# Ordering of the input-gate weight load at the end of the last attention phase, ahead of the GRU input-projection block

A Trainium2 kernel in raw Bass, reviewed for correctness before it was run.

## The reference

~~~python
import numpy as np
import jax
import jax.numpy as jnp
def _softmax(x, axis=-1):
    return jax.nn.softmax(x, axis=axis)
def _gelu(x):
    return jax.nn.gelu(x, approximate=True)
def _silu(x):
    return jax.nn.silu(x)
def _sigmoid(x):
    return jax.nn.sigmoid(x)
def _layernorm(x, axis=-1, eps=1e-05):
    m = jnp.mean(x, axis=axis, keepdims=True)
    v = jnp.var(x, axis=axis, keepdims=True)
    return (x - m) / jnp.sqrt(v + eps)
def _scatter_add(tgt, idx, src, axis=0):
    return tgt.at[idx].add(src)
def _segment_sum(src, seg, n):
    return jax.ops.segment_sum(src, seg, n)
kernel_name = 'mk_cond_resid_d4_seqx_r4_20ee24'
def setup_inputs(seed: int=0):
    np.random.seed(seed)
    _w = jnp.asarray
    def _rec_inputs():
        import jax
        import jax.numpy as jnp
        _rk = jax.random.key(seed)
        x = -0.0003929 + 0.9999 * jax.random.normal(jax.random.fold_in(_rk, 1), (4, 512, 512), jnp.float32)
        _lenS = 512 - jax.random.randint(jax.random.fold_in(_rk, 7), (4,), 0, max(1, 512 // 4) + 1, jnp.int32)
        _lenS2 = 512 - jax.random.randint(jax.random.fold_in(_rk, 8), (4,), 0, max(1, 512 // 4) + 1, jnp.int32)
        cond_2048 = 0.00782532 + 1.00527 * jax.random.normal(jax.random.fold_in(_rk, 11), (4, 512), jnp.float32)
        return (x, cond_2048)
    x, cond_2048 = _rec_inputs()
    def _L0_cond_setup():
        import jax, jax.numpy as jnp
        import numpy as np
        HEADS = 16
        EPS = 1e-06
        def _rms_norm(x, g):
            xf = x.astype(jnp.float32)
            y = xf * jax.lax.rsqrt(jnp.mean(xf * xf, axis=-1, keepdims=True) + EPS)
            return y.astype(x.dtype) * g
        key = jax.random.key(seed)
        ks = jax.random.split(key, 6)
        b, n, dim, emb_dim = (4, 512, 512, 512)
        d_head = dim // HEADS
        return {'x': jax.random.normal(ks[0], (b, n, dim), jnp.float32), 'emb': jax.random.normal(ks[1], (b, 1, emb_dim), jnp.float32), 'W_emb': jax.random.normal(ks[2], (emb_dim, 2 * dim), jnp.float32) * emb_dim ** (-0.5), 'b_emb': jnp.zeros((2 * dim,), jnp.float32), 'g_norm': jnp.ones((dim,), jnp.float32), 'W_qkv': jax.random.normal(ks[3], (dim, 3 * dim), jnp.float32) * dim ** (-0.5), 'g_q': jnp.ones((d_head,), jnp.float32), 'g_k': jnp.ones((d_head,), jnp.float32), 'W_out': jax.random.normal(ks[4], (dim, dim), jnp.float32) * dim ** (-0.5)}
    _L0_cond_all = _L0_cond_setup()
    _L0_cond_in = {k: v for k, v in _L0_cond_all.items() if k in ('W_emb', 'b_emb', 'g_norm', 'W_qkv', 'g_q', 'g_k', 'W_out')}
    del _L0_cond_all
    def _L1_cond_setup():
        import jax, jax.numpy as jnp
        import numpy as np
        B, T, D = (16, 128, 512)
        key = jax.random.key(seed)
        k0, k1, k2, k3 = jax.random.split(key, 4)
        scale = 1.0 / np.sqrt(D)
        return {'initial_state': jax.random.normal(k0, (B, D), jnp.float32), 'inputs': jax.random.normal(k1, (B, T, D), jnp.float32), 'W_ih': jax.random.normal(k2, (D, 3 * D), jnp.float32) * scale, 'W_hh': jax.random.normal(k3, (D, 3 * D), jnp.float32) * scale, 'b_ih': jnp.zeros((3 * D,), jnp.float32), 'b_hh': jnp.zeros((3 * D,), jnp.float32)}
    _L1_cond_all = _L1_cond_setup()
    _L1_cond_in = {k: v for k, v in _L1_cond_all.items() if k in ('W_ih', 'W_hh', 'b_ih', 'b_hh')}
    del _L1_cond_all
    def _L2_cond_setup():
        import jax, jax.numpy as jnp
        import numpy as np
        key = jax.random.key(seed)
        k1, k2 = jax.random.split(key)
        B, T, C, K = (4, 1024, 512, 4)
        x = jax.random.normal(k1, (B, T, C), dtype=jnp.float32)
        w = jax.random.normal(k2, (K, 1, C), dtype=jnp.float32) * 0.1
        return {'x': x, 'w': w}
    _L2_cond_all = _L2_cond_setup()
    _L2_cond_in = {k: v for k, v in _L2_cond_all.items() if k in ()}
    del _L2_cond_all
    def _L3_cond_setup():
        import jax, jax.numpy as jnp
        import numpy as np
        key = jax.random.key(seed)
        k1, k2, k3 = jax.random.split(key, 3)
        B, L, D, K = (4, 1024, 512, 4)
        x = jax.random.normal(k1, (B, L, D), dtype=jnp.float32)
        w = jax.random.normal(k2, (K, 1, D), dtype=jnp.float32) * 0.1
        b = jax.random.normal(k3, (D,), dtype=jnp.float32) * 0.1
        return {'x': x, 'w': w, 'b': b}
    _L3_cond_all = _L3_cond_setup()
    _L3_cond_in = {k: v for k, v in _L3_cond_all.items() if k in ('b',)}
    del _L3_cond_all
    return {'x': x, 'cond_2048': cond_2048, 'L0_cond_W_emb': _L0_cond_in['W_emb'], 'L0_cond_b_emb': _L0_cond_in['b_emb'], 'L0_cond_g_norm': _L0_cond_in['g_norm'], 'L0_cond_W_qkv': _L0_cond_in['W_qkv'], 'L0_cond_g_q': _L0_cond_in['g_q'], 'L0_cond_g_k': _L0_cond_in['g_k'], 'L0_cond_W_out': _L0_cond_in['W_out'], 'L1_cond_W_ih': _L1_cond_in['W_ih'], 'L1_cond_W_hh': _L1_cond_in['W_hh'], 'L1_cond_b_ih': _L1_cond_in['b_ih'], 'L1_cond_b_hh': _L1_cond_in['b_hh'], 'L3_cond_b': _L3_cond_in['b']}
def reference(x, cond_2048, L0_cond_W_emb, L0_cond_b_emb, L0_cond_g_norm, L0_cond_W_qkv, L0_cond_g_q, L0_cond_g_k, L0_cond_W_out, L1_cond_W_ih, L1_cond_W_hh, L1_cond_b_ih, L1_cond_b_hh, L3_cond_b):
    import jax
    import jax.numpy as jnp
    def _L0_cond_ref(x, emb, W_emb, b_emb, g_norm, W_qkv, g_q, g_k, W_out):
        import jax, jax.numpy as jnp
        import numpy as np
        HEADS = 16
        EPS = 1e-06
        def _rms_norm(x, g):
            xf = x.astype(jnp.float32)
            y = xf * jax.lax.rsqrt(jnp.mean(xf * xf, axis=-1, keepdims=True) + EPS)
            return y.astype(x.dtype) * g
        b, n, dim = x.shape
        h = HEADS
        d = dim // h
        scale_shift = emb @ W_emb + b_emb
        scale, shift = jnp.split(scale_shift, 2, axis=-1)
        xn = _rms_norm(x, g_norm) * (1.0 + scale) + shift
        qkv = xn @ W_qkv
        qkv = qkv.reshape(b, n, 3, h, d)
        q, k, v = jnp.moveaxis(qkv, 2, 0)
        q = jnp.swapaxes(q, 1, 2)
        k = jnp.swapaxes(k, 1, 2)
        v = jnp.swapaxes(v, 1, 2)
        q = _rms_norm(q, g_q)
        k = _rms_norm(k, g_k)
        logits = jnp.einsum('bhqd,bhkd->bhqk', q, k) * d ** (-0.5)
        attn = jax.nn.softmax(logits, axis=-1)
        o = jnp.einsum('bhqk,bhkd->bhqd', attn, v)
        o = jnp.swapaxes(o, 1, 2).reshape(b, n, dim)
        return o + o @ W_out
    def _L1_cond_ref(initial_state, inputs, W_ih, W_hh, b_ih, b_hh):
        import jax, jax.numpy as jnp
        import numpy as np
        B, T, D = (16, 128, 512)
        def cell(h, x):
            gi = x @ W_ih + b_ih
            gh = h @ W_hh + b_hh
            i_r, i_z, i_n = jnp.split(gi, 3, axis=-1)
            h_r, h_z, h_n = jnp.split(gh, 3, axis=-1)
            r = jax.nn.sigmoid(i_r + h_r)
            z = jax.nn.sigmoid(i_z + h_z)
            n = jnp.tanh(i_n + r * h_n)
            h_new = (1.0 - z) * n + z * h
            return (h_new, h_new)
        xs = jnp.swapaxes(inputs, 0, 1)
        _, hs = jax.lax.scan(cell, initial_state, xs)
        return jnp.swapaxes(hs, 0, 1)
    def _L2_cond_ref(x, w):
        import jax, jax.numpy as jnp
        import numpy as np
        K = w.shape[0]
        C = x.shape[-1]
        y = jax.lax.conv_general_dilated(x, w, window_strides=(1,), padding=[(K - 1, 0)], dimension_numbers=('NHC', 'HIO', 'NHC'), feature_group_count=C)
        return y
    def _L3_cond_ref(x, w, b):
        import jax, jax.numpy as jnp
        import numpy as np
        K = w.shape[0]
        D = x.shape[-1]
        y = jax.lax.conv_general_dilated(x, w, window_strides=(1,), padding=[(K - 1, 0)], feature_group_count=D, dimension_numbers=('NWC', 'WIO', 'NWC'))
        return y + b
    x = x + _L0_cond_ref(x, cond_2048[:, None, :], L0_cond_W_emb, L0_cond_b_emb, L0_cond_g_norm, L0_cond_W_qkv, L0_cond_g_q, L0_cond_g_k, L0_cond_W_out)
    x = x + _L1_cond_ref(cond_2048, x, L1_cond_W_ih, L1_cond_W_hh, L1_cond_b_ih, L1_cond_b_hh)
    x = x + _L2_cond_ref(x, cond_2048[:, None, :])
    x = x + _L3_cond_ref(x, cond_2048[:, None, :], L3_cond_b)
    return x
_drawn_inputs = setup_inputs
def setup_inputs(seed=0):
    import zlib
    import numpy as np
    out = dict(_drawn_inputs(seed))
    spreads = {'L0_cond_b_emb': (0.0, 0.1),
     'L0_cond_g_norm': (1.0, 0.2),
     'L0_cond_g_q': (1.0, 0.6),
     'L0_cond_g_k': (1.0, 0.6),
     'L1_cond_b_ih': (0.0, 0.329),
     'L1_cond_b_hh': (0.0, 0.53)}
    factors = {'L3_cond_b': 8.0}
    for name, (base, spread) in spreads.items():
        noise = np.random.default_rng([zlib.crc32(name.encode()), seed]).standard_normal(out[name].shape)
        drawn = base * np.exp(spread * noise) if base else spread * noise
        out[name] = jnp.asarray(drawn.astype(out[name].dtype))
    for name, factor in factors.items():
        out[name] = (out[name] * factor).astype(out[name].dtype)
    return out
~~~

## The kernel before

This version failed with a data race:

~~~text
RaceCondition: Single-core race (core 0)
READ(arena) without proper synchronization with prior op WRITE(arena) that updates last_load0 to 80, but this READ only waited on last_load0 >= 0. The prior op is SDMA packets on HWDGE queue of SP (qSPDynamicHW) engines 0,1,2,3,4,5,6,7,8,9,10,11,12,13,14,15 (#38 on engine 0).
Prior Instruction I-3555 :  SP DMACopy wait:S[last_pe]>=248 out=[dt.float32@arena_set:[[24624, 32], [1536, 4], [1, 1536]]] in=[dt.float32@in_L1_cond_W_ih_set:[[1536, 32], [49152, 4], [1, 1536]]] queue=qSPDynamicHW mode=Copy oob_is_err=True cce_op=AluOpType.bypass single_packet=False ant_dge_precooked=True  update:S[last_load0]+=16
Current Instruction I-5144 :  PE Matmult out=[dt.float32@bank0_set:[[512, 128], [1, 512]]] in=[dt.float32@arena_set:[[24624, 128], [1, 512]], dt.float32@seq_set+3:[[8240, 128], [1, 128]]] start_tensor_calc=True stop_tensor_calc=False tile_size=(128, 128) tile_position=(0, 0) 
~~~

Parts that the change does not touch are left out, as marked.

~~~python
import concourse.bass as bass
from concourse import mybir
from contextlib import ExitStack
F32 = mybir.dt.float32
ALU = mybir.AluOpType
ACT = mybir.ActivationFunctionType
AX = mybir.AxisListType
B, T, D, HEADS = 4, 512, 512, 16
P = 128
C = D // P
NG = 4
DH = D // HEADS
TAPS = B
PAD = TAPS - 1
TP = T + PAD
TB = T // P
NI = C * B
EPS = 1e-6
R_COND, R_GN, R_B3, R_BES, R_BEH, R_BI, R_BH, R_GQ, R_GK = 0, 4, 5, 6, 7, 8, 11, 14, 15
class Queue:
    def __init__(self, sem):
        self.sem, self.items, self.at, self.dmas = sem, [], {}, []
    def add(self, name, waits, fn, dmas=1):
        assert name not in self.at, name
        self.items.append((name, waits, fn))
        self.at[name] = len(self.items)
        self.dmas.append(dmas)
    def run(self, eng, passes, apart=None):
        if isinstance(self.sem, list):
            for sem, n in zip(self.sem, self.dmas):
                eng.sem_inc(sem, 16 * n)
        else:
            eng.sem_inc(self.sem, len(self.items))
        if passes == 1:
            self.one_pass(eng, 0, apart, alone=True)
# ... lines 36 to 38 left out
    def one_pass(self, eng, it, apart, alone=False):
        passed = {}
        for i, (name, waits, fn) in enumerate(self.items):
            for w in waits:
                q, other, before = w if len(w) == 3 else (*w, False)
                if other not in q.at or (alone and before):
                    continue
                n, total = q.at[other], len(q.items)
                if isinstance(q.sem, list):
                    sem, value = q.sem[n - 1], (it + (1 if before else 2)) * (16 * q.dmas[n - 1])
                else:
                    if before:
# ... lines 51 to 53 left out
                    passed[id(q)] = n
                    sem, value = q.sem, it * total + (total + n)
                eng.wait_ge(sem, value)
                if apart is not None:
                    eng.sem_inc(apart, 1)
            done = fn(eng, it)
            if isinstance(self.sem, list):
                for d in done:
                    d.then_inc(self.sem[i], 16)
                assert len(done) == self.dmas[i]
            else:
                done.then_inc(self.sem, 1)
def regroup(src, dst):
    return (src.rearrange("p (g c j) -> p c g j", g=NG, c=C), dst.rearrange("p (c g j) -> p c g j", g=NG, c=C))
# ... lines 68 to 70 left out
def build(nc, x, cond, W_emb, b_emb, g_norm, W_qkv, g_q, g_k, W_out, W_ih, W_hh, b_ih, b_hh, b3, out):
    with ExitStack() as ctx:
        def sb(name, shape):
            return ctx.enter_context(nc.sbuf_tensor(name, shape, F32))
        def sem(name):
            return ctx.enter_context(nc.semaphore(name))
        bank = [ctx.enter_context(nc.psum_tensor(f"bank{i}", [P, 512], F32)) for i in range(8)]
# ... lines 78 to 87 left out
        seq2 = arena2[:].rearrange("p (i t) -> p i t", i=NI)
        wih = arena2[:, 0:C * 3 * D].rearrange("p (c n) -> p c n", c=C)
        at = [0]
        def take(n):
            at[0] += n
            assert at[0] <= 48 * T
            return arena[:, at[0] - n:at[0]]
        wqkv = take(C * 3 * D).rearrange("p (c n) -> p c n", c=C)
        wout = take(C * D).rearrange("p (c n) -> p c n", c=C)
# ... lines 97 to 109 left out
        NP = 8
# ... lines 111 to 123 left out
        NS, QK, SS, OB = 3, 5, 6, 7
        OBANK = [1, 4, 6, 5]
        LAG = 3
        NM = HEADS * TB
        MC = NG * TB
        wq = wqkv.rearrange("p k (s c n) -> p k s c n", s=3, c=C)
        wo = wout.rearrange("p k (c n) -> p k c n", c=C)
        def phase(name, batches, attend, prepare):
            qs_ = Queue([sem(f"{name}_load{i}") for i in range(4)])
            qw = Queue([sem(f"{name}_emb")])
            qa, qv, qg, qp = [Queue(sem(f"{name}_{q}")) for q in ("act", "dve", "pool", "pe")]
            first = batches[0]
            def following(b):
# ... lines 137 to 139 left out
            def load_x():
                qs_.add("x", [(qa, "xp3", True), (qa, "sq3", True)],
                        lambda e, b: [e.dma_start(x_nat, xv[bass.ds(following(b), 1)].rearrange("a p t n -> p (a t) n"))])
            def scale_now():
# ... lines 144 to 146 left out
            def squares(t):
                qa.add(f"sq{t}", [(qs_, "x"), (qa, f"sq{t - 1}" if t else "oe0")],
                       lambda e, b: e.activation(bank[OB][:], x_nat[:, t, :], ACT.Square, accum_out=ssx[:, t:t + 1]))
                if t == TB - 1:
                    qa.add("lnx", [(qa, "sq3"), (qv, "eps")], lambda e, b: e.activation(lnx, ssx, ACT.Ln, bias=eps, scale=1.0 / D))
                    qa.add("rsx", [(qa, "lnx")], lambda e, b: e.activation(rsx, lnx, ACT.Exp, scale=-0.5))
            def group(t):
                def copy(e, b):
                    src, dst = regroup(x_nat[:, t, :], xp[:, t, :])
                    return e.activation(dst, src, ACT.Copy)
                qa.add(f"xp{t}", [(qs_, "x"), (qg, "o23", True)], copy)
            def transposes(e, dst, c):
                for t in range(TB):
# ... lines 160 to 256 left out
                prior = (qe, f"p{m - 2}") if m >= 2 else ((qv, "o11", True) if m else (qa, f"p{NM - 2}", True))
                qp.add(f"T{m}", [(qg, f"n{m}"), prior], tr)
                free = (qp, f"pv{m // MC - 1}") if m >= MC else (qp, "pv3", True)
                if m % 2 == 0:
                    qa.add(f"p{m}", [(qp, f"T{m}"), free], lambda e, b: e.activation(pT[:, g, t, :], dst[:], ACT.Copy))
                else:
                    qv.add(f"p{m}", [(qp, f"T{m}"), free], lambda e, b: e.tensor_copy(pT[:, g, t, :], dst[:]))
            def values(c):
                def pv(e, b):
                    for k in range(TB):
                        for g in range(NG):
                            last = e.matmul(bank[OB][32 * g:32 * g + DH, :],
                                            v_nat[:, k, 128 * c + 32 * g:128 * c + 32 * g + DH],
                                            pT[:, g, :, 128 * k:128 * k + 128], start=k == 0, stop=k == TB - 1)
                    return last
                qp.add(f"pv{c}", [(qa, f"p{MC * c + MC - 2}"), (qv, f"p{MC * c + MC - 1}"), (qa, "ve3"),
                                  (qa, f"oe{c - 1}" if c else "ve3"), (qa, "sq3" if c else "ve3")], pv)
                qa.add(f"oe{c}", [(qp, f"pv{c}"), (qv, "o13", True)],
                       lambda e, b: e.activation(oT[:, c, :], bank[OB][:], ACT.Copy))
            def oproj(c, chunks):
                def products(e, b):
                    for k in chunks:
                        last = e.matmul(bank[OBANK[c]][:], wo[:, k, c], oT[:, k, :], start=k == 0, stop=k == C - 1)
                    return last
                return products
            def project_o_early(c):
                prior = ((qa, f"e{NM - 1}"), (qv, f"p{NM - 1}"))[c]
                qp.add(f"op{c}early", [(qa, "oe2"), prior], oproj(c, range(C - 1)))
            def project_o(c):
                prior = [[], [], [(qa, "kl0"), (qa, "kl3")], [(qv, "kn0"), (qv, "kn3")]][c]
                qp.add(f"op{c}", [(qa, "oe3")] + prior, oproj(c, range(C - 1 if c < 2 else 0, C)))
                tmp = xp[:, c, :]
                qv.add(f"o1{c}", [(qp, f"op{c}"), (qg, f"o2{c}", True)],
                       lambda e, b: e.tensor_tensor(tmp, bank[OBANK[c]][:], oT[:, c, :], ALU.add))
                qg.add(f"o2{c}", [(qv, f"o1{c}"), (qa, f"xr{c}", True)],
                       lambda e, b: e.tensor_tensor(seq_at(c, own(b)), seq_at(c, own(b)),
                                                    tmp.rearrange("p (a t) -> p a t", a=1), ALU.add))
            sT = oT[:, 1, 0:256].rearrange("p (q c i) -> p q c i", q=2, c=C)
            def clear():
                qv.add("stage", [], lambda e, b: e.memset(stage, 0.0))
                qv.add("bank0", [], lambda e, b: e.memset(bank[0][:, 0:256], 0.0))
                qv.add("ones", [], lambda e, b: e.memset(ones[:], 0.0))
                qv.add("maskn", [], lambda e, b: e.memset(maskn, 0.0))
                qv.add("eps", [], lambda e, b: e.memset(eps, EPS))
                for g in range(NG):
                    q = slice(32 * g, 32 * g + 32)
                    qv.add(f"ones{g}", [(qv, "ones")], lambda e, b, q=q: e.memset(ones[q, q], 1.0))
                    qv.add(f"maskn{g}", [(qv, "maskn")],
                           lambda e, b, q=q, g=g: e.memset(maskn[q, g:g + 1], -float(DH) ** -0.5))
                qg.add("ident0", [], lambda e, b: e.memset(ident[:], 0.0))
                qg.add("ident", [(qg, "ident0")], lambda e, b: e.affine_select(
                    out=ident[:], in_=ident[:], compare_op=ALU.not_equal, fill=1.0, base=0,
                    pattern=[[-1, P]], channel_multiplier=1))
                qg.add("pad", [], lambda e, b: e.memset(seq[:, :, 0:PAD], 0.0))
            def load_weights():
                qs_.add("wqkv", [], lambda e, b: load_rows(e, whh[:], W_qkv), NG)
                qs_.add("wout", [], lambda e, b: load_rows(e, v_nat, W_out), NG)
            def load_vectors():
                def load(e, b):
                    many = [(R_COND + i, cond[i, :]) for i in range(B)] + [(R_GN, g_norm), (R_B3, b3)]
                    many += [(R_BES + q, b_emb[q * D:q * D + D]) for q in range(2)]
                    many += [(R_BI + q, b_ih[q * D:q * D + D]) for q in range(3)]
                    many += [(R_BH + q, b_hh[q * D:q * D + D]) for q in range(3)]
                    done = [e.dma_start(stage[r:P:32, :], v.rearrange("(g n) -> g n", g=NG)) for r, v in many]
                    for g in range(NG):
                        for r, v in ((R_GQ, g_q), (R_GK, g_k)):
                            done.append(e.dma_start(stage[32 * g + r:32 * g + r + 1, 0:DH],
                                                    v.rearrange("(a n) -> a n", a=1)))
                    return done
                qs_.add("vec", [(qv, "stage")], load, B + 10 + 2 * NG)
                qv.add("vecT", [(qs_, "vec")], lambda e, b: e.transpose(
                    vecT[:], stage.rearrange("p (c i) -> p c i", c=C)))
            def modulation():
                wv = wemb.rearrange("p c (q G n) -> p c q G n", q=2, G=NG)
                def emb(e, b):
                    for k in range(C):
                        for G in range(NG):
                            last = e.matmul(bank[0][32 * G:32 * G + B, 0:256], vecT[:, k, 0:B], wv[:, k, :, G, :],
                                            start=k == 0, stop=k == C - 1)
                    return last
                qp.add("emb", [(qw, "wemb"), (qv, "vecT"), (qv, "bank0")], emb)
                qv.add("sT", [(qp, "emb")], lambda e, b: e.transpose(
                    sT, bank[0][:, 0:256].rearrange("p (q c i) -> p q c i", q=2, c=C)))
                for c in range(C):
                    qv.add(f"scale{c}", [(qv, "sT")], lambda e, b, c=c: e.tensor_scalar(
                        modT[:, 0, c, :], sT[:, 0, c, 0:B], vecT[:, c, R_BES:R_BES + 1], 1.0, ALU.add, ALU.add))
                    qv.add(f"shift{c}", [(qv, "sT")], lambda e, b, c=c: e.tensor_scalar(
                        modT[:, 1, c, :], sT[:, 1, c, 0:B], vecT[:, c, R_BEH:R_BEH + 1], None, ALU.add))
                for c in range(C):
                    qv.add(f"mod{c}", [(qv, f"scale{c}")], lambda e, b, c=c: e.tensor_scalar(
                        modT[:, 0, c, :], modT[:, 0, c, :], vecT[:, c, R_GN:R_GN + 1], None, ALU.mult))
            def regroup_all(name, src, dst, queues, waits, order):
                for i in order:
                    a, d = regroup(src[:, i * D:i * D + D], dst[:, i * D:i * D + D])
                    if queues[i % len(queues)] is qa:
                        qa.add(f"{name}{i}", waits, lambda e, b, a=a, d=d: e.activation(d, a, ACT.Copy))
                    else:
                        qv.add(f"{name}{i}", waits, lambda e, b, a=a, d=d: e.tensor_copy(d, a))
            def flat(v):
                return v.rearrange("p c n -> p (c n)")
            def spread_vectors():
                for q in range(2):
                    qv.add(f"bias{q}", [(qv, "vecT")], lambda e, b, q=q: e.tensor_tensor(
                        bias_g[:, q, :], vecT[:, :, R_BI + q], vecT[:, :, R_BH + q], ALU.add))
                qv.add("bias2", [(qv, "vecT")], lambda e, b: e.tensor_copy(bias_g[:, 2, :], vecT[:, :, R_BI + 2]))
                for i in range(0, NI, 2):
                    for s in range(2):
                        cs = slice(2 * (i // 8), 2 * (i // 8) + 2)
                        qv.add(f"tap{i}{s}", [], lambda e, b, i=i, s=s, cs=cs: e.tensor_copy(
                            tap[:, :, i:i + 2, s], vecT[:, cs, 0:TAPS].rearrange("p c k -> p k c")))
                        qv.add(f"b3{i}{s}", [], lambda e, b, i=i, s=s, cs=cs: e.tensor_copy(
                            b3x[:, i:i + 2, s], vecT[:, cs, R_B3]))
            if not attend:
                clear()
                qw.add("wemb", [], lambda e, b: load_rows(e, wemb, W_emb), NG)
                load_x()
                load_vectors()
                load_weights()
                for t in range(TB):
                    squares(t)
                for t in range(TB):
                    group(t)
                for c in range(C):
                    turn_x(c)
                for t in range(TB):
                    scale_x(t)
                modulation()
                scale_now()
                for c in range(C):
                    turn_xn(c)
                for s in range(2):
                    regroup_all("rg", flat(whh), flat(wqkv), (qa, qv), [(qs_, "wqkv")], range(s, 3 * C, 3))
                regroup_all("wo", flat(v_nat), flat(wout), (qv,), [(qs_, "wout")], range(C))
                spread_vectors()
                norm_start(0, 0)
                norm_start(1, 0)
                regroup_all("rg", flat(whh), flat(wqkv), (qv,), [(qs_, "wqkv")], range(2, 3 * C, 3))
                for s in range(2):
                    norm_end(s, 0)
                    norm_apply(s, 0)
                for g in range(NG):
                    mask(0, g)
            if attend and prepare:
                load_x()
                scale_now()
            beside = {m: [] for m in range(NM + LAG + 1)}
            if attend:
                for c in range(1, C):
                    m = MC * (c - 1)
                    for off, f, s in ((1, norm_start, 0), (4, norm_end, 0), (5, norm_apply, 0),
                                      (7, norm_start, 1), (10, norm_end, 1), (11, norm_apply, 1)):
                        beside[m + off].append((f, s, c))
                    for g in range(NG):
                        beside[m + 6 + g].append((mask, c, g))
                for t in range(TB):
                    beside[2 + 4 * t].append((project_v, t))
                beside[NM + 1].append((project_o_early, 0))
            if attend and prepare:
                for t in range(TB):
                    beside[24 + t].append((squares, t))
                    beside[37 + t].append((group, t))
                    beside[45 + t].append((turn_x, t))
                    beside[49 + t // 2].append((scale_x, t))
                    beside[52 + t].append((turn_xn, t))
                for m, f, s in ((56, norm_start, 0), (59, norm_end, 0), (60, norm_apply, 0),
                                (NM, norm_start, 1), (NM + LAG, norm_end, 1), (NM + LAG, norm_apply, 1)):
                    beside[m].append((f, s, 0))
                for g in range(NG):
                    beside[61 + g].append((mask, 0, g))
            if attend:
                beside[NM + LAG].append((project_o_early, 1))
            for m in range(NM + LAG + 1):
                if attend:
                    if m < NM:
                        products(m)
                    if LAG <= m < NM + LAG:
                        turn(m - LAG)
                    if m > LAG and m % MC == LAG:
                        values(m // MC - 1)
                    if m < NM:
                        exponentials(m)
                    if 1 <= m <= NM:
                        normalise(m - 1)
                for f, *args in beside[m]:
                    f(*args)
            if attend and not prepare:
                qs_.add("wih", [(qp, "k3")], lambda e, b: load_rows(e, wqkv, W_ih), NG)
            if attend:
                for c in range(C):
                    project_o(c)
            passes = len(batches)
            with nc.Block() as block:
                @block.sync
                def _(e):
                    if attend and prepare:
                        for d in load_rows(e, whh[:], W_hh):
                            d.then_inc(s_whh, 16)
                    qs_.run(e, passes)
                    if not prepare:
                        e.wait_ge(s_whh, NG * 16)
                @block.scalar
                def _(e):
                    e.preload_act_table_set("natural_log_exp_and_others")
                    qw.run(e, passes)
                    qa.run(e, passes)
                @block.vector
                def _(e):
                    qv.run(e, passes)
                @block.gpsimd
                def _(e):
                    qg.run(e, passes, apart=s_apart)
                @block.tensor
                def _(e):
                    qp.run(e, passes)
        s_whh = sem("s_whh")
        s_apart = sem("s_apart")
        phase("first", [-1], attend=False, prepare=True)
        phase("most", list(range(B - 1)), attend=True, prepare=True)
        phase("last", [B - 1], attend=True, prepare=False)
        SLOT, RING, HALF = 384, 16, 8
        w_ih = wqkv
        gi_n = arena[:, 6144:6144 + (T + 1) * NI].rearrange("p (t i) -> p t i", i=NI)
        stg = arena[:, 14352:14352 + 2 * NG * SLOT].rearrange("p (s g n) -> p s g n", s=2, g=NG)
        bias_rz = arena[:, 17424:17424 + 2 * D].rearrange("p (q n) -> p q n", q=2)
        ring = arena[:, 18448:18448 + RING * SLOT].rearrange("p (s n) -> p s n", s=RING)
        bias_hh = arena2[:, 0:2 * D].rearrange("p (q n) -> p q n", q=2)
        w_n = arena2[:, 2 * D:2 * D + C * D].rearrange("p (k n) -> p k n", k=C)
        gi_d = nc.dram_tensor("gi_d", (B, T, NG, SLOT), F32).ap()
        gi_units = [(t, b) for t in range(TB) for b in range(B)]
        g_bias, g_sum = sem("g_bias"), sem("g_sum")
        g_rz, g_n = sem("g_rz"), sem("g_n")
        g_add, g_act, g_wn = sem("g_add"), sem("g_act"), sem("g_wn")
        g_store = [sem("g_store0"), sem("g_store1")]
        NB = 3
        def broadcast(v):
            return v.rearrange("(a n) -> a n", a=1).broadcast_to([P, v.shape[0]])
        with nc.Block() as block:
            @block.sync
            def _(e):
                e.dma_start(bias_rz.rearrange("p q n -> p (q n)"), broadcast(b_ih[0:2 * D])).then_inc(g_bias, 16)
                e.dma_start(bias_hh.rearrange("p q n -> p (q n)"), broadcast(b_hh[0:2 * D])).then_inc(g_bias, 16)
                for i in range(2):
                    for g in range(NG):
                        e.dma_start(stg[:, i, g, 0:256].rearrange("p (h a n) -> p h a n", h=2, a=2)[:, :, 1, :],
                                    broadcast(b_hh[2 * D + P * g:2 * D + P * g + P]).rearrange("p (h n) -> p h n", h=2)
                                    ).then_inc(g_bias, 16)
                for i, (t, b) in enumerate(gi_units):
                    e.wait_ge(g_add, 2 * i + 2)
                    e.dma_start(gi_d[b, P * t:P * t + P].rearrange("t g n -> t (g n)"),
                                stg[:, i % 2].rearrange("p g n -> p (g n)")).then_inc(g_store[i % 2], 16)
                for i in range(2):
                    e.wait_ge(g_store[i], 16 * len(range(i, len(gi_units), 2)))
            @block.tensor
            def _(e):
                for i, (t, b) in enumerate(gi_units):
                    rows = slice(PAD + P * t, PAD + P * t + P)
                    for q in range(2):
                        u = 2 * i + q
                        if u >= NB:
                            e.wait_ge(g_add, u - NB + 1)
                        for k in range(C):
                            last = e.matmul(bank[u % NB][:], seq5[:, k // 2, b, k % 2, rows], w_ih[:, k, q * D:q * D + D],
                                            start=k == 0, stop=k == C - 1)
                        last.then_inc(g_rz, 1)
                    c, u = b, i
                    if u >= NB:
                        e.wait_ge(g_act, u - NB + 1)
                    if u == 0:
                        e.wait_ge(g_wn, C)
                    for k in range(C):
                        last = e.matmul(bank[NB + u % NB][:], w_n[:, k, P * c:P * c + P], seq5[:, k // 2, :, k % 2, rows],
                                        start=k == 0, stop=k == C - 1)
                    last.then_inc(g_n, 1)
            @block.vector
            def _(e):
                e.wait_ge(g_bias, 16 * (2 + 2 * NG))
                e.tensor_tensor(bias_rz, bias_rz, bias_hh, ALU.add).then_inc(g_sum, 1)
                e.memset(ring.rearrange("p s n -> p (s n)"), 0.0)
                e.memset(gi_n[:, T, :], 0.0)
                e.wait_ge(g_sum, 1)
                for i, (t, b) in enumerate(gi_units):
                    if i >= 2:
                        e.wait_ge(g_store[i % 2], 16 * (i // 2))
                    for q in range(2):
                        u = 2 * i + q
                        dst = (stg[:, i % 2, :, 0:256].rearrange("p g (h a n) -> p g h a n", h=2, a=2)[:, :, :, 0, :],
                               stg[:, i % 2, :, 256:SLOT].rearrange("p g (h n) -> p g h n", h=2))[q]
                        e.wait_ge(g_rz, u + 1)
                        e.tensor_tensor(dst, bank[u % NB][:].rearrange("p (g h n) -> p g h n", g=NG, h=2),
                                        bias_rz[:, q, :].rearrange("p (g h n) -> p g h n", g=NG, h=2), ALU.add
                                        ).then_inc(g_add, 1)
            @block.scalar
            def _(e):
                for k in range(C):
                    src, dst = regroup(w_ih[:, k, 2 * D:3 * D], w_n[:, k])
                    e.activation(dst, src, ACT.Copy).then_inc(g_wn, 1)
                for i, (t, c) in enumerate(gi_units):
                    e.wait_ge(g_n, i + 1)
                    dst = gi_n[:, P * t:P * t + P, :].rearrange("p t (h b c) -> p h c b t", h=2, b=B)[:, c // 2, c % 2]
                    e.activation(dst, bank[NB + i % NB][:].rearrange("p (b t) -> p b t", b=B), ACT.Identity,
                                 bias=bias_g[:, 2, c:c + 1]).then_inc(g_act, 1)
        used = [0]
        prob_flat = prob[:].rearrange("p a t -> p (a t)")
        def tile(shape):
            n = 1
            for d in shape[1:]:
                n *= d
            used[0] += n
            assert used[0] <= NP * T
            v = prob_flat[:, used[0] - n:used[0]]
            if len(shape) == 2:
                return v
            if len(shape) == 3:
                return v.rearrange("p (a b) -> p a b", a=shape[1])
            return v.rearrange("p (a b c) -> p a b c", a=shape[1], b=shape[2])
        HW, NH = 36, NI // 2
        hb = tile([P, 2, 2, HW])
        trn = tile([P, 2, 2, P])
        trz = tile([P, 2, 64])
        r_d0 = tile([P, 2, 2 * NH])
        pre = tile([P, 2, 2 * NH])
        z_d1 = tile([P, 2, 4 * NH])
        zero = tile([P, P])
        prd = tile([P, 2, TAPS * NI * 2])
        st = {n: sem(n) for n in ("s_clear", "s_open", "s_h", "s_rn", "s_z", "s_tr", "s_sig", "s_pre",
                                  "s_tanh", "s_seed_rn", "s_seed_z", "s_x3", "s_pool")}
        s_ring = [sem("s_ring0"), sem("s_ring1")]
        RN, RZ = (0, 1), (2, 3)
        N_CLEAR = 9
        def h_of(u, h):
            return hb[:, u, h, 0:4 * NH].rearrange("p (i s) -> p i s", s=4)[:, :, 3]
        OB0, NOB, NNAT = 4, 4, 6
        POOL_OPS = 9
        nat = arena[:, 0:NNAT * D].rearrange("p (i n) -> p i n", i=NNAT)
        units = [(i // B, i % B) for i in range(TB * B)]
        s_turned = sem("out_turned")
        s_nat = (sem("out_nat_act"), sem("out_nat_dve"))
        s_store = [sem(f"out_store{i}") for i in range(NNAT)]
        def out_turn(e):
            for i, (t, b) in enumerate(units):
                if b == 0:
                    e.wait_ge(st["s_pool"], POOL_OPS * (P // 2) * (t + 1))
                if i >= NOB:
                    e.wait_ge(s_nat[(i - NOB) % 2], (i - NOB) // 2 + 1)
                for c in range(C):
                    last = e.transpose(
                        bank[OB0 + i % NOB][:].rearrange("p (g c j) -> p g c j", g=NG, c=C)[:, :, c, :],
                        seq5[:, c // 2, b, c % 2, P * t:P * t + P], ident[:])
                last.then_inc(s_turned, 1)
        def out_copy(e, odd, copy):
            for i in range(odd, len(units), 2):
                if i >= NNAT:
                    e.wait_ge(s_store[i % NNAT], 16 * (i // NNAT))
                e.wait_ge(s_turned, i + 1)
                copy(nat[:, i % NNAT, :], bank[OB0 + i % NOB][:]).then_inc(s_nat[odd], 1)
        def out_store(e):
            for i, (t, b) in enumerate(units):
                e.wait_ge(s_nat[i % 2], i // 2 + 1)
                e.dma_start(out[b, P * t:P * t + P, :], nat[:, i % NNAT, :]).then_inc(s_store[i % NNAT], 16)
            for i in range(NNAT):
                e.wait_ge(s_store[i], 16 * len(range(i, len(units), NNAT)))
        def load_ring(e, half, first):
            for g in range(NG):
                e.dma_start(ring[32 * g:32 * g + B, HALF * half:HALF * half + HALF, :],
                            gi_d[:, bass.ds(first, HALF), g, :]).then_inc(s_ring[half], 16)
        with nc.Block() as block:
            @block.sync
            def _(e):
                for half in range(2):
                    load_ring(e, half, HALF * half)
                with e.Fori(1, T // RING) as it:
                    for half in range(2):
                        e.wait_ge(st["s_seed_z"], it * (2 * RING) + 2 * HALF * (half - 1))
                        load_ring(e, half, it * RING + HALF * half)
                e.sem_inc(s_ring[0], 16 * NG)
                out_store(e)
            @block.vector
            def _(e):
                c = st["s_clear"]
                for v in (hb.rearrange("p u h w -> p (u h w)"), r_d0, zero, seq2[:, :, 0:PAD],
                          trn.rearrange("p h q w -> p (h q w)")):
                    e.memset(v, 0.0).then_inc(c, 1)
                e.memset(z_d1, -1.0).then_inc(c, 1)
                e.wait_ge(c, 6)
                e.memset(z_d1.rearrange("p h (i s) -> p (h i) s", s=4)[:, :, 0], 0.0).then_inc(c, 1)
                for h in range(2):
                    e.tensor_copy(h_of(0, h).rearrange("p (b c) -> p b c", b=B),
                                  vecT[:, 2 * h:2 * h + 2, 0:B].rearrange("p c b -> p b c")).then_inc(c, 1)
                e.wait_ge(c, N_CLEAR)
                e.sem_inc(st["s_h"], 2)
                with e.Fori(0, T // 2) as it:
                    for u in range(2):
                        t = it * 2 + u
                        half = (e.snap(2 * t + 1), e.snap(2 * t + 2))
                        h4 = e.snap(2 * t + 4)
                        now = e.snap(t + PAD)
                        def turn_rn(h):
                            e.wait_ge(st["s_rn"], half[h])
                            e.transpose(trn[:, h].rearrange("p q (i c s) -> p q c i s", c=2, s=2)[:, :, :, :, 0],
                                        bank[RN[h]][:, 0:P].rearrange("p (q c i) -> p q c i", q=2, c=2)
                                        ).then_inc(st["s_tr"], 1)
# ... lines 658 to 808 left out
_INS = ['x', 'cond_2048', 'L0_cond_W_emb', 'L0_cond_b_emb', 'L0_cond_g_norm', 'L0_cond_W_qkv', 'L0_cond_g_q',
        'L0_cond_g_k', 'L0_cond_W_out', 'L1_cond_W_ih', 'L1_cond_W_hh', 'L1_cond_b_ih', 'L1_cond_b_hh', 'L3_cond_b']
def kernel(**inputs):
# ... lines 812 to 816 left out
    for name in _INS:
        a = np.ascontiguousarray(inputs[name])
        arrays[f"in_{name}"] = a
        args.append(nc.dram_tensor(f"in_{name}", a.shape, mybir.dt.from_np(a.dtype), kind="ExternalInput").ap())
    args.append(nc.dram_tensor("out_0", (B, T, D), F32, kind="ExternalOutput").ap())
# ... lines 822 to 825 left out
~~~

## The change

The last attention pass reuses the `wqkv` region: once its last K projection is done, SP loads `W_ih` there, so that the transfer overlaps the rest of attention. The following block reads the region as `w_ih`, for the r and z products on PE and for the regrouped n-gate copy on ACT. SP now waits for the whole load before it leaves the phase's block, beside the existing wait for `W_hh`, so every engine enters the next block with both weights in place.

~~~diff
--- before.py
+++ after.py
@@ -453,8 +453,9 @@
                             d.then_inc(s_whh, 16)
                     qs_.run(e, passes)
                     if not prepare:
                         e.wait_ge(s_whh, NG * 16)
+                        e.wait_ge(qs_.sem[qs_.at["wih"] - 1], 2 * NG * 16)
                 @block.scalar
                 def _(e):
                     e.preload_act_table_set("natural_log_exp_and_others")
                     qw.run(e, passes)
~~~

## The check

The check is the build for the chip, then a run in the instruction-level simulator with its race detector on. The run must end, and the outputs must be finite and agree with the reference within bounds. The ways it can end:

A. it passes
B. a data race: two accesses to the same memory (SBUF, PSUM or DRAM) that nothing orders, a PSUM bank conflict among them
C. a semaphore race: a wait that different increments can meet, or an increment or clear that is not ordered with a wait and can change what the wait sees
D. deadlock or hang: instructions wait on each other for ever, whether the build finds the cycle, the simulator stops, or the run times out
E. NaN or inf turns up in an output or on the way
F. wrong values: finite, but they differ from the reference by more than the check allows
G. a read of memory that was never written or still holds another tile's data, or an access out of bounds
H. the build refuses the kernel: no space, an operand or instruction that the hardware rules do not allow, or a check of the builder such as low-precision accumulation
I. the chip stops the program with an error

## The review, before the run

**The reported race.** The write is the `wih` DMA into `wqkv`. The read is the first r/z matmul through `w_ih = wqkv`. No item in the last phase waits on `wih`, so the block's end said nothing about that DMA. The new line makes SP wait on it inside the same block.

**Right semaphore.** In phase "last", `attend` is true and `prepare` is false. `load_x`, `load_vectors` and `load_weights` are therefore not called, and `wih` is the only visible item of `qs_`. `qs_.at["wih"] - 1` is 0, which agrees with `last_load0` in the report. The line sits under `if not prepare`, so the other phases never look the name up.

**Right value.** `run` first does `eng.sem_inc(sem, 16 * n)`, which gives 64. The four DMAs of `load_rows` then add 16 each, giving 80, 96, 112 and 128. The 80 matches the report. The wait is `2 * NG * 16` = 128, reachable only when all four have landed in full. A smaller value could be met by parts of different DMAs; the total cannot. `one_pass` uses the same value for list queues on the first trip.

**No new cycle.** The load waits for `(qp, "k3")` only. No item in this phase waits on SP, so PE reaches k3 and the DMAs finish. The `s_whh` total is also exact: four DMAs in "most", waited at `NG * 16` = 64.

**Reaching PE and ACT.** The wait is on SP, so PE and ACT depend on the join at the end of `nc.Block()`. The `W_hh` wait and every hand-over between phases use the same join. ACT's `regroup(w_ih[:, k, 2 * D:3 * D], w_n[:, k])` is covered too.

**Overwriting `wqkv` early.** The `k3` projection is traced at m = 16·2 + 7 = 39. `project_v` is traced at m = 2, 6, 10 and 14. PE finishes matmuls in order, so those weight reads precede the load.

**Other DMAs left open.** `x`, `vec`, `wqkv`, `wout` and `wemb` all have consumers that wait. `W_hh` is waited for on SP. None remains.

**Input-projection block.**
- Arena ranges: `w_ih` 0–6144, `gi_n` to 14352, `stg` to 17424, `bias_rz` to 18448, `ring` to 24592. The row is 24624, and nothing overlaps.
- arena2: `bias_hh` 0–1024 and `w_n` 1024–3072 are disjoint.
- `g_bias`: 10 DMAs give 160; DVE waits for 16·(2+8) = 160.
- Banks 0–2: PE waits for `g_add` at u−2 before reuse. Banks 3–5 do the same with `g_act`. `g_wn` reaches 4 before the first n matmul.
- `stg`: reuse waits for `16 * (i // 2)`, exactly the earlier stores of that parity. Only one store per semaphore is in flight.
- Layout: the load puts row 128g+32c+j on partition 32g+j, chunk c, matching `seq`. `w_n` columns are regrouped the same way, while r and z keep natural columns for `gi_d`.

**Scan block, visible parts.**
- `gi_d` is read after both `g_store` waits reach 128.
- `ring` half 0 reloads after `s_seed_z` reaches 16, which is eight steps at the two increments per step that the formula implies.
- `s_clear` counts 5+1+1+2 = 9.
- The tiles use 1296 of 4096 columns.
- The `nat` and bank recycling counts in `out_turn`, `out_copy` and `out_store` agree.

**Build and numerics.** The earlier version built and simulated as far as I-5144. The edit adds one semaphore wait, with no operand, shape or arithmetic change.

**Least trusted.** The recurrent loop body is left out, and the earlier run stopped before reaching it. A second race or wrong values there would show only now. The visible hand-overs into it count correctly.

A 0.80, B 0.08, C 0.02, D 0.02, E 0.01, F 0.05, G 0.01, H 0.005, I 0.005

Forecast: A.

## The result

The version failed with a semaphore race.

~~~text
SemaphoreRace: SP (I-5586) increments semaphore 151:s_ring0 from 2048 to 2112 and is not ordered after Activation (I-6935)'s wait for it >= 2048, which can be met by SP (I-5545) (incremented it to 2000), SP (I-5550) (incremented it to 2016), SP (I-5555) (incremented it to 2032), SP (I-5560) (incremented it to 2048) and also by this update: on hardware the wait may pass after either.
~~~

## The repair

A later version passed the same check. Against the failing version:

~~~diff
--- before.py
+++ after.py
@@ -623,18 +623,19 @@
         with nc.Block() as block:
             @block.sync
             def _(e):
                 for half in range(2):
                     load_ring(e, half, HALF * half)
                 with e.Fori(1, T // RING) as it:
                     for half in range(2):
                         e.wait_ge(st["s_seed_z"], it * (2 * RING) + 2 * HALF * (half - 1))
                         load_ring(e, half, it * RING + HALF * half)
+                e.wait_ge(st["s_seed_z"], 2 * T)
                 e.sem_inc(s_ring[0], 16 * NG)
                 out_store(e)
             @block.vector
             def _(e):
                 c = st["s_clear"]
                 for v in (hb.rearrange("p u h w -> p (u h w)"), r_d0, zero, seq2[:, :, 0:PAD],
                           trn.rearrange("p h q w -> p (h q w)")):
                     e.memset(v, 0.0).then_inc(c, 1)
                 e.memset(z_d1, -1.0).then_inc(c, 1)
~~~

## Why

**Where the fault is.** It is in the scan block, in lines the change did not touch. On SP, after the ring loop, come:

`e.sem_inc(s_ring[0], 16 * NG)`
`out_store(e)`

The increment has no wait of its own. The last wait before it is the one inside the loop.

**Counts on `s_ring[0]`.** Each `load_ring` issues NG = 4 DMAs of 16, which is 64. Half 0 is loaded once before the loop and once in each trip of `e.Fori(1, T // RING)`. With T // RING = 32 that is 31 trips, so 32 loads and 32 · 64 = 2048. The last half-0 load takes the count from 1984 through 2000, 2016, 2032 and 2048. These are the four SP increments that the message names. The bare `sem_inc` then adds 64, giving 2112.

**Why the wait is ambiguous.** Activation waits for `s_ring0` >= 2048, meaning that the last half-0 load has landed. In the last trip, it = 31:
- half 0 is issued after `s_seed_z` >= 31·32 − 16 = 976;
- half 1 is issued after `s_seed_z` >= 992;
- the `sem_inc` follows as soon as half 1 has been issued.

At two increments per step, 992 stands for 496 steps seeded. The last half-0 load holds steps 496 to 503. So 992 says nothing about Activation having passed its wait for 2048, nor about that load having landed. `dma_start` only issues the transfer.

If the extra 64 came while the count stood at 1984, it alone would give 2048. The wait could then pass with none of the four transfers complete. The simulator happened to make the increment from 2048, and the checker objects because nothing forces that order.

**Why the loads in the loop are safe.** The half-0 load of trip `it` waits for `s_seed_z` >= 32·it − 16. By then every step served by the previous half-0 load has been seeded. The bare increment stands where a load with it = 32 would stand, whose gate by the same formula would be 1008. The latest gate before it is 992.

**The repair.** The one added line is `e.wait_ge(st["s_seed_z"], 2 * T)`, a wait for 1024. All 512 steps are then seeded, so the last ring slots have been consumed and the wait for 2048 lies in the past. Only then does SP raise the count to 2112. This orders the two events and so cures the ambiguity; it does not merely hide it. The later version passed, so nothing needed 2112 before `s_seed_z` could reach 1024. A wait for 1008 would follow the loop's own rule; not run.

**What is unrelated.** The added wait on `wih` has no part in this. The count on `s_ring0` had reached 2048, so the run was past the read that the first race reported. That earlier race had stopped the simulator before the scan.

**Not settled.** The Activation code that waits, and any wait that needs 2112, lie in the omitted lines. A look-ahead wait at the end of the last step for a load that does not exist would explain the extra 64, but that is inference. So is the reading that `s_seed_z` rises only after the ring slots are used.

## On a chip

It could do harm: if the extra 64 arrives while the last half-0 load is in flight, the wait for 2048 can pass early and steps 496 to 503 may use stale ring slots. This rests on the code and on the Trainium skill's page on DMA, which says that only the full semaphore count shows that the data has landed. Whether the eight steps between the gates 976 and 992 would always hide it by timing is not shown.

## The review in hindsight

The miss is in the scan paragraph: "`ring` half 0 reloads after `s_seed_z` reaches 16", followed later by "The visible hand-overs into it count correctly." The review checked the gate on the reloads and never mentioned the increment after the loop, `e.sem_inc(s_ring[0], 16 * NG)`, although that line is printed.

It had the right test in hand. For `wih` it argued that a smaller value "could be met by parts of different DMAs; the total cannot." Applied to `s_ring[0]`, 32 loads give 2048, and one further ungated 64 from SP makes 2048 reachable from 1984 without the last load. The last gate before it, 992, covers only steps up to 495. By this count a consumer waiting for the last half-0 load would wait for 2048, so the risk could be seen without the Activation code.

The review did name the recurrent part as least trusted and noted that the earlier run had not reached it. But the risk it named there was a "second race or wrong values", and it gave C 0.02. Its account of the `wih` wait itself holds up, since the run went past that read.

## What to carry to other kernels

When a fix lets a run go further, audit the part that had never run as if it were new code. For a semaphore raised by DMAs, list every other increment on it, above all a bare `sem_inc` that makes up a count after a loop. Ask of each whether it can arrive before the last real transfer counted by a wait that the real transfers alone should meet has landed; if so, gate it, for instance on the consumer's progress, as the loop's own loads are gated, and check that this progress does not itself need the increment.
